# A change to a kernel

A Trainium2 kernel in Tile for eight cores. Each change is traced through the code before it is run; then its result is given, and at the end why.

## The inputs

From the reference program:

~~~python
kernel_name = 'mk_flamingo_gated_d1_seqx_r4_fad4f6'
~~~

The reference program's inputs, by name, type and shape, before any split over the cores:

~~~text
x: bfloat16 [8, 512, 256]
ctx_1024: bfloat16 [8, 512, 256]
g_xattn: bfloat16 [1]
g_ffn: bfloat16 [1]
L0_ffn_wq: bfloat16 [256, 256]
L0_ffn_wk: bfloat16 [256, 256]
L0_ffn_wv: bfloat16 [256, 256]
L0_ffn_wo: bfloat16 [256, 256]
L0_ffn_w_router: bfloat16 [256, 8]
L0_ffn_wg: bfloat16 [8, 256, 704]
L0_ffn_wu: bfloat16 [8, 256, 704]
L0_ffn_wd: bfloat16 [8, 704, 256]
L0_ffn_g1: bfloat16 [256]
L0_ffn_g2: bfloat16 [256]
~~~

## The kernel

This version passes the check below.

~~~python
import numpy as np
import ml_dtypes
import concourse.bass as bass
from concourse import mybir
from concourse import dve_ops
F = mybir.ActivationFunctionType
A = mybir.AluOpType
AX = mybir.AxisListType
BF = mybir.dt.bfloat16
F32 = mybir.dt.float32
F16 = mybir.dt.float16
U32 = mybir.dt.uint32
I32 = mybir.dt.int32
ET = mybir.EngineType
C8 = ("core_a", "core_b", "hbm")
PSUM = bass.MemoryType.PSUM
BIG = 3.0e38
RLO, RHI = 1.0e-33, 1.0e32
HS = (0, 2, 1, 3, 4, 6)
WHY = "counts and offsets of 512 picks over 8 experts: 1..256 and 0..512 by construction"
def input_shard_spec():
    return {"x": (C8, None, None), "ctx_1024": (C8, None, None)}
def _consts():
    p = np.arange(128)
    ident = np.eye(128, dtype=np.float32)
    U = (p[:, None] < p[None, :]).astype(np.float32)
    ones = np.ones((128, 128), np.float32)
    inv = 1.0 / 10000.0 ** (np.arange(0, 16, 2, dtype=np.float32) / 16)
    t = np.arange(512, dtype=np.float32)
    fr = np.einsum("i,j->ij", t, inv).astype(np.float32)
    cos, sin = np.cos(fr), np.sin(fr)
    c16 = np.concatenate([cos, cos], -1).reshape(4, 128, 16).transpose(1, 0, 2).reshape(128, 64)
    s16 = np.concatenate([-sin, sin], -1).reshape(4, 128, 16).transpose(1, 0, 2).reshape(128, 64)
    cb = np.concatenate([U, ones, c16, s16], 1).astype(ml_dtypes.bfloat16)
    i8 = np.tile(np.arange(8, dtype=np.float32), (128, 1))
    mincnt = np.tile(np.repeat(np.array([1.0, 0.0], np.float32), 8), (128, 1))
    cf = np.concatenate([i8, mincnt], 1).astype(np.float32)
    i512 = np.tile(np.arange(512, dtype=np.float16), (128, 1))
    return ident.astype(ml_dtypes.bfloat16), cb, cf, i512
def bcast(ap, dims):
    return bass.AP(ap.tensor, ap.offset, [ap.ap[0]] + list(dims))
def kernel(tc, ins, outs):
    nc = tc.nc
    V, S, T, G, SY = nc.vector, nc.scalar, nc.tensor, nc.gpsimd, nc.sync
    out = outs[0]
    idn, cbn, cfn, ion = _consts()
    idd = nc.inline_tensor(idn, name="idd")
    cbd = nc.inline_tensor(cbn, name="cbd")
    cfd = nc.inline_tensor(cfn, name="cfd")
    iod = nc.inline_tensor(ion, name="iod")
    with tc.sbuf_pool(name="sb", bufs=1) as sb, \
            tc.sbuf_pool(name="wk", bufs=2) as wk, \
            tc.sbuf_pool(name="w1", bufs=1) as w1, \
            tc.sbuf_pool(name="pp", bufs=3) as pp, \
            tc.sbuf_pool(name="xep", bufs=2) as xep, \
            tc.tile_pool(name="pss", bufs=2, space=PSUM) as pss, \
            tc.tile_pool(name="pso", bufs=1, space=PSUM) as pso, \
            tc.tile_pool(name="psm", bufs=3, space=PSUM) as psm:
        x_sb = sb.tile([128, 4, 256], BF, name="x_sb")
        c_sb = sb.tile([128, 4, 256], BF, name="c_sb")
        big = sb.tile([128, 4, 4, 16, 32], BF, name="big", tag="big")
        cp, xn, qp, kp = (big[:, i] for i in range(4))
        ident_t = sb.tile([128, 128], BF, name="ident_t")
        cf = sb.tile([128, 24], F32, name="cf")
        cb = sb.tile([128, 384], BF, name="cb")
        iota = sb.tile([128, 512], F16, name="iota")
        gx = sb.tile([128, 2], BF, name="gx")
        xs = ins["x"][0].rearrange("(t p) d -> p t d", p=128)
        cs_ = ins["ctx_1024"][0].rearrange("(t p) d -> p t d", p=128)
        SY.dma_start(out=x_sb[:, 0:1], in_=xs[:, 0:1])
        S.dma_start(out=c_sb[:, 0:2], in_=cs_[:, 0:2])
        SY.dma_start(out=c_sb[:, 2:4], in_=cs_[:, 2:4])
        S.dma_start(out=ident_t[:], in_=idd[:])
        SY.dma_start(out=x_sb[:, 1:4], in_=xs[:, 1:4])
        ident = ident_t[:]
        warm = sb.tile([128, 1], F32, name="warm")
        mh = sb.tile([128, 1], F32, name="mh")
        V.memset(warm[:], 0.0)
        S.activation(warm[:], warm[:], F.Exp)
        G.memset(mh[:], -0.5)
        def rsqrt(o, v):
            G.tensor_tensor(o, v, bcast(mh[:], [(0, v.free_size())]), A.pow)
        def flat(a):
            return a.rearrange("p t h c -> p (t h) c")
        qzs = [sb.tile([128, 4, 4, 128], BF, name=f"qz{i}") for i in range(3)]
        def qz_zero(i):
            G.memset(qzs[i][:].rearrange("p a b c -> p (a b c)").bitcast(F32), 0.0)
        S.dma_start(out=gx[:, 0:1], in_=bass.AP(ins["g_xattn"], 0, [[0, 128], [1, 1]]))
        S.dma_start(out=gx[:, 1:2], in_=bass.AP(ins["g_ffn"], 0, [[0, 128], [1, 1]]))
        tg = sb.tile([128, 2], F32, name="tg")
        S.activation(tg[:], gx[:], F.Tanh)
        va1 = sb.tile([128, 4, 16, 17], BF, name="va1")
        va2 = sb.tile([128, 4, 16, 17], BF, name="va2")
        SY.dma_start(out=cb[:], in_=cbd[:])
        SY.dma_start(out=cf[:], in_=cfd[:])
        SY.dma_start(out=iota[:], in_=iod[:])
        Umat, ones = cb[:, 0:128], cb[:, 128:256]
        cosv = cb[:, 256:320].rearrange("p (t f) -> p t f", t=4)
        sinv = cb[:, 320:384].rearrange("p (t f) -> p t f", t=4)
        iota8, mincnt = cf[:, 0:8], cf[:, 8:24]
        g12b = sb.tile([128, 2, 2], BF, name="g12b")
        SY.dma_start(out=g12b[:, 0, :], in_=ins["L0_ffn_g1"].rearrange("(k p) -> p k", p=128))
        SY.dma_start(out=g12b[:, 1, :], in_=ins["L0_ffn_g2"].rearrange("(k p) -> p k", p=128))
        g2b = sb.tile([128, 256], BF, name="g2b")
        SY.dma_start(out=g2b[:], in_=bass.AP(ins["L0_ffn_g2"], 0, [[0, 128], [1, 256]]))
        wqkv = sb.tile([128, 2, 768], BF, name="wqkv")
        for i, n in enumerate(("wq", "wk", "wv")):
            SY.dma_start(out=wqkv[:, :, i * 256:(i + 1) * 256], in_=ins["L0_ffn_" + n].rearrange("(k p) n -> p k n", p=128))
        wo = sb.tile([128, 2, 256], BF, name="wo")
        SY.dma_start(out=wo[:], in_=ins["L0_ffn_wo"].rearrange("(k p) n -> p k n", p=128))
        wr = sb.tile([128, 2, 8], BF, name="wr")
        SY.dma_start(out=wr[:], in_=ins["L0_ffn_w_router"].rearrange("(k p) n -> p k n", p=128))
        wg = sb.tile([128, 8, 2, 768], BF, name="wg")
        wu = sb.tile([128, 8, 2, 768], BF, name="wu")
        wd = sb.tile([128, 8, 6, 256], BF, name="wd")
        for e0 in range(0, 8, 4):
            es = slice(e0, e0 + 4)
            SY.dma_start(out=wg[:, es, :, 0:704], in_=ins["L0_ffn_wg"][es].rearrange("e (k p) h -> p e k h", p=128))
            SY.dma_start(out=wu[:, es, :, 0:704], in_=ins["L0_ffn_wu"][es].rearrange("e (k p) h -> p e k h", p=128))
            for e in range(e0, e0 + 4):
                SY.dma_start(out=wd[:, e, 0:5, :], in_=ins["L0_ffn_wd"][e, 0:640].rearrange("(i p) d -> p i d", p=128))
            SY.dma_start(out=wd[0:64, es, 5, :], in_=ins["L0_ffn_wd"][es, 640:704].rearrange("e p d -> p e d"))
        kT = sb.tile([128, 4, 512], BF, name="kT")
        kT2 = sb.tile([128, 4, 512], BF, name="kT2")
        st0 = sb.tile([128, 4, 6], F32, name="st0")
        mv0 = sb.tile([128, 4, 2], F32, name="mv0")
        ve0 = sb.tile([128, 4], F32, name="ve0")
        rs0 = sb.tile([128, 4], F32, name="rs0")
        def ev(E, d, src):
            (S.copy if E is S else V.tensor_copy)(d, src)
        def pad_g(src, dst, g, E):
            ps = psm.tile([128, 4, 128], BF, name="tp", tag="m")
            for t in range(4):
                T.transpose(ps[:, t, :], src[:, t, g * 4:(g + 1) * 4, :].rearrange("p a b -> p (a b)"), ident)
            ev(E, dst[:, g, :], ps[:].rearrange("p t c -> p (t c)"))
        def pad_t(src, dst, t, E, g0=0, g1=4):
            ps = psm.tile([128, 4, 128], BF, name="tp", tag="m")
            for g in range(g0, g1):
                T.transpose(ps[:, g, :], src[:, t, g * 4:(g + 1) * 4, :].rearrange("p a b -> p (a b)"), ident)
            ev(E, dst[:, g0:g1, t * 128:(t + 1) * 128], ps[:, g0:g1])
        def pad_q(src, ph, g0=0, g1=4):
            dst = qzs[ph % 3]
            t = ph % 4
            ps = psm.tile([128, 4, 128], BF, name="tp", tag="m")
            for g in range(g0, g1):
                T.transpose(ps[:, g, :], src[:, t, g * 4:(g + 1) * 4, :].rearrange("p a b -> p (a b)"), ident)
            for j in range(4):
                r = slice(32 * j, 32 * j + 32)
                V.tensor_copy(dst[r, g0:g1, j, :], ps[r, g0:g1])
        def ln0(t):
            V.bn_stats(st0[:, t, :], x_sb[:, t, :])
            V.bn_aggr(mv0[:, t, :], st0[:, t, :])
            V.tensor_scalar(ve0[:, t:t + 1], mv0[:, t, 1:2], 1e-5, None, A.add)
            rsqrt(rs0[:, t:t + 1], ve0[:, t:t + 1])
            V.tensor_scalar(xn[:, t, :, 0:16], x_sb[:, t, :].rearrange("p (h d) -> p h d", d=16), mv0[:, t, 0:1], rs0[:, t:t + 1], A.subtract, A.mult)
        def heads(a):
            return a.rearrange("p (h d) -> p h d", d=16)
        pool_start = tc.manual_schedule(engines={ET.Pool, ET.DVE, ET.PE})
        pool_start.__enter__()
        G.memset(xn[:, 0, :, 16:32], 0.0)
        qz_zero(0)
        V.memset(flat(cp)[:, :, 16:32], 0.0)
        V.memset(flat(cp)[:, :, 16:19], 1.0)
        for t in (2, 3):
            S.copy(cp[:, t, :, 0:16], heads(c_sb[:, t, :]))
        V.bn_stats(st0[:, 0, :], x_sb[:, 0, :])
        V.bn_aggr(mv0[:, 0, :], st0[:, 0, :])
        V.tensor_scalar(ve0[:, 0:1], mv0[:, 0, 1:2], 1e-5, None, A.add)
        rsqrt(rs0[:, 0:1], ve0[:, 0:1])
        for t in (0, 1):
            V.tensor_copy(cp[:, t, :, 0:16], heads(c_sb[:, t, :]))
        pad_g(cp, kT, 0, S)
        pad_g(cp, kT, 1, S)
        V.tensor_scalar(xn[:, 0, :, 0:16], heads(x_sb[:, 0, :]), mv0[:, 0, 0:1], rs0[:, 0:1], A.subtract, A.mult)
        pad_q(xn, 0, 0, 1)
        V.memset(flat(xn)[:, 16:64, 16:32], 0.0)
        G.memset(va1[:, :, :, 16:17], 1.0)
        for t in range(4):
            G.tensor_copy(va1[:, t, :, 0:16], heads(c_sb[:, t, :]))
        g12 = sb.tile([128, 2, 2], F32, name="g12")
        tgh = sb.tile([128, 1], F32, name="tgh")
        eEs = [sb.tile([128, 2, 256], BF, name=f"eE{i}") for i in range(2)]
        xes = [sb.tile([128, 2, 768], BF, name=f"xe{i}") for i in range(2)]
        eoTs = [sb.tile([128, 2, 768], BF, name=f"eoT{i}") for i in range(2)]
        ntg = sb.tile([128, 1], F32, name="ntg")
        sk = sb.tile([128, 2, 2, 512], BF, name="sk")
        sel = sb.tile([128, 2, 512], BF, name="sel")
        cnts = [sb.tile([1, 21], I32, name=f"cnt{i}") for i in range(2)]
        def pool_setup():
            qz_zero(1)
            for t in range(1, 4):
                V.bn_stats(st0[:, t, :], x_sb[:, t, :])
                V.bn_aggr(mv0[:, t, :], st0[:, t, :])
            V.tensor_scalar(ve0[:, 1:4], mv0[:, 1:4, 1], 1e-5, None, A.add)
            rsqrt(rs0[:, 1:4], ve0[:, 1:4])
            for t in range(1, 4):
                V.tensor_scalar(xn[:, t, :, 0:16], heads(x_sb[:, t, :]), mv0[:, t, 0:1], rs0[:, t:t + 1], A.subtract, A.mult)
            qz_zero(2)
            G.tensor_copy(g12[:], g12b[:])
            for k in range(2):
                G.tensor_scalar(wqkv[:, k, :], wqkv[:, k, :], g12[:, 0, k:k + 1], None, A.mult)
                G.tensor_scalar(wr[:, k, :], wr[:, k, :], g12[:, 1, k:k + 1], None, A.mult)
            G.memset(flat(qp)[:, :, 16:32], 0.0)
            G.memset(flat(kp)[:, :, 16:32], 0.0)
            G.memset(flat(kp)[:, :, 16:19], 1.0)
            G.memset(flat(qp)[:, :, 16:17], -200.0)
            G.memset(qp[0:32, 0, :, 16:17], -40.0)
            G.memset(va2[:, :, :, 16:17], 1.0)
            G.tensor_scalar(tgh[:], tg[:, 1:2], 0.5, None, A.mult)
            G.tensor_scalar(ntg[:], tg[:, 1:2], -0.5, None, A.mult)
            for i in range(2):
                G.memset(eEs[i][:], 0.0)
                G.memset(xes[i][:, :, 512:768], 0.0)
                for c, v in ((16, 1), (17, 512), (18, 2), (19, 0)):
                    G.memset(cnts[i][:, c:c + 1], v)
            G.memset(wg[:, :, :, 704:768], 0.0)
            G.memset(wu[:, :, :, 704:768], 0.0)
            G.memset(wd[64:128, :, 5, :], 0.0)
        x1 = sb.tile([128, 4, 256], F32, name="x1")
        x2 = sb.tile([128, 4, 256], F32, name="x2")
        base = sb.tile([128, 4, 256], F32, name="base")
        ll = sb.tile([128, 8, 16], F32, name="ll")
        l1, l2 = ll[:, 0:4], ll[:, 4:8]
        wbs = [sb.tile([128, 2, 2], BF, name=f"wb{i}") for i in range(2)]
        wss = [sb.tile([128, 4], F32, name=f"ws{i}") for i in range(2)]
        swTs = [sb.tile([128, 4, 256], BF, name=f"swT{i}") for i in range(2)]
        hr = sb.tile([128, 4, 256], BF, name="hr")
        mine = sb.tile([128, 4, 256], BF, name="mine")
        hhs, sss, mxs, mis = [], [], [], []
        for hf in range(2):
            hhs.append(sb.tile([128, 2, 256], F32, name=f"hh{hf}"))
            sss.append(sb.tile([128, 2], F32, name=f"ss{hf}"))
            mxs.append(sb.tile([128, 2, 8], F32, name=f"mx{hf}"))
            mis.append(sb.tile([128, 2, 8], U32, name=f"mi{hf}"))
        def steps(ph, kTs, va, oh):
            causal, t = divmod(ph, 4)
            nb = t + 1 if causal else 4
            qz = qzs[ph % 3]
            units = [(g, kt) for g in range(4) for kt in range(nb)]
            n_mm = 16 * nb
            cnt = [0]
            res = []
            for i in range(0, len(units), 2):
                box = {}
                def st(i=i, box=box):
                    ps = pss.tile([128, 2, 512], F32, name="s", tag="s")
                    box["s"] = ps
                    for u in range(2):
                        g, kt = units[i + u]
                        T.matmul(ps[:, u, :], kTs[:, g, kt * 128:(kt + 1) * 128], qz[:, g].rearrange("p j q -> p (j q)"), start=True, stop=True)
                def ex(i=i, box=box):
                    P = pp.tile([128, 2, 512], BF, name="P", tag="P")
                    box["p"] = P
                    S.activation(P[:], box["s"][:], F.Exp, scale=0.25)
                    for u in range(2):
                        if causal and units[i + u][1] == t:
                            v = bcast(P[:, u, 0:1], [(128, 4), (1, 128)])
                            G.affine_select(v, v, [[0, 4], [1, 128]], A.is_ge, 0.0, base=0, channel_multiplier=-1)
                def pv(i=i, box=box):
                    if "o" not in oh:
                        oh["o"] = pso.tile([128, 512], F32, name="o", tag="o")[:, 0:272].rearrange("p (h c) -> p h c", c=17)
                    o = oh["o"]
                    for u in range(2):
                        g, kt = units[i + u]
                        for j in range(4):
                            h = 4 * g + j
                            cnt[0] += 1
                            T.matmul(o[:, h, :], box["p"][:, u, j * 128:(j + 1) * 128], va[:, kt, h, :],
                                     start=cnt[0] == 1, stop=cnt[0] == n_mm)
                res.append([st, ex, pv, [], []])
            return res
        def x_post(t, o):
            tight = t >= 2
            rc = l1[:, t, :]
            pr = wk.tile([128, 16, 16], F32, name="pr")
            V.reciprocal(rc, o[:, :, 16])
            V.tensor_tensor(pr[:], o[:, :, 0:16], bcast(rc, [(1, 16), (0, 16)]), A.mult)
            V.scalar_tensor_tensor(x1[:, t, :], pr[:].rearrange("p a b -> p (a b)"), tg[:, 0:1], x_sb[:, t, :], A.mult, A.add)
            st = wk.tile([128, 6], F32, name="st")
            mv = wk.tile([128, 2], F32, name="mv")
            vv = wk.tile([128, 2], F32, name="vv")
            rr = wk.tile([128, 2], F32, name="rr")
            V.bn_stats(st[:], x1[:, t, :])
            V.bn_aggr(mv[:], st[:])
            V.tensor_scalar(vv[:, 0:1], mv[:, 1:2], 1.0 + 1e-6, 1e-11, A.mult, A.add)
            V.tensor_scalar(vv[:, 1:2], mv[:, 1:2], 1e-5, None, A.add)
            rsqrt(rr[:], vv[:])
            yield
            yield
            if not tight:
                yield
            xr = wk.tile([128, 256], BF, name="xr")
            V.tensor_scalar(xr[:], x1[:, t, :], mv[:, 0:1], rr[:, 0:1], A.subtract, A.mult)
            yield
            tp = psm.tile([128, 2, 128], BF, name="tp2", tag="m")
            for k in range(2):
                T.transpose(tp[:, k, :], xr[:, k * 128:(k + 1) * 128], ident)
            if not tight:
                yield
            xrT = wk.tile([128, 2, 128], BF, name="xrT")
            V.tensor_copy(xrT[:], tp[:])
            yield
            pv = psm.tile([128, 256], F32, name="pv", tag="m")
            for k in range(2):
                T.matmul(pv[:], xrT[:, k, :], wqkv[:, k, 512:768], start=k == 0, stop=k == 1)
            pq = psm.tile([128, 512], F32, name="pq", tag="m")
            for i in range(2):
                for k in range(2):
                    T.matmul(pq[:, i * 256:(i + 1) * 256], xrT[:, k, :], wqkv[:, k, i * 256:(i + 1) * 256], start=i + k == 0, stop=i + k == 2)
            yield
            pq3 = pq[:].rearrange("p (h f) -> p h f", f=16)
            t1 = w1.tile([128, 32, 16], BF, name="t1")
            t2 = w1.tile([128, 32, 16], BF, name="t2")
            c = cosv[:, t, :]
            s0, s1 = sinv[:, t, 0:8], sinv[:, t, 8:16]
            V.tensor_copy(va2[:, t, :, 0:16], heads(pv[:]))
            V.tensor_tensor(t1[:], pq3, bcast(c, [(0, 32), (1, 16)]), A.mult)
            if not tight:
                yield
            V.tensor_tensor(t2[:, :, 0:8], pq3[:, :, 8:16], bcast(s0, [(0, 32), (1, 8)]), A.mult)
            V.tensor_tensor(t2[:, :, 8:16], pq3[:, :, 0:8], bcast(s1, [(0, 32), (1, 8)]), A.mult)
            yield
            V.tensor_tensor(qp[:, t, :, 0:16], t1[:, 0:16, :], t2[:, 0:16, :], A.add)
            V.tensor_tensor(kp[:, t, :, 0:16], t1[:, 16:32, :], t2[:, 16:32, :], A.add)
            G.tensor_scalar(x2[:, t, :], x1[:, t, :], mv[:, 0:1], rr[:, 1:2], A.subtract, A.mult)
            yield
            if t == 3:
                pad_q(qp, 4 + t)
            else:
                ps = psm.tile([128, 4, 128], BF, name="tp", tag="m")
                for g in range(4):
                    T.transpose(ps[:, g, :], qp[:, t, g * 4:(g + 1) * 4, :].rearrange("p a b -> p (a b)"), ident)
                qc = wk.tile([128, 4, 128], BF, name="qc")
                V.tensor_copy(qc[:], ps[:])
                for j in range(4):
                    r = slice(32 * j, 32 * j + 32)
                    SY.dma_start(out=qzs[(4 + t) % 3][r, :, j, :], in_=qc[r])
            yield
            pad_t(kp, kT2, t, V)
        def s_post(tt, o):
            hf, t = divmod(tt, 2)
            lastt = tt == 3
            E = S if lastt else V
            hh, ss = hhs[hf], sss[hf]
            rc = l2[:, tt, :]
            ao = wk.tile([128, 256], BF, name="ao")
            V.reciprocal(rc, o[:, :, 16])
            V.tensor_tensor(heads(ao[:]), o[:, :, 0:16], bcast(rc, [(1, 16), (0, 16)]), A.mult)
            yield
            tp = psm.tile([128, 2, 128], BF, name="tp3", tag="m")
            for k in range(2):
                T.transpose(tp[:, k, :], ao[:, k * 128:(k + 1) * 128], ident)
            aoT = wk.tile([128, 2, 128], BF, name="aoT")
            ev(E, aoT[:], tp[:])
            yield
            ph = psm.tile([128, 256], F32, name="ph", tag="m")
            for k in range(2):
                T.matmul(ph[:], aoT[:, k, :], wo[:, k, :], start=k == 0, stop=k == 1)
            if lastt:
                yield
            hb = wk.tile([128, 256], BF, name="hb")
            if lastt:
                V.tensor_tensor(hb[:], ph[:], x2[:, tt, :], A.add)
            V.tensor_tensor(hh[:, t, :], ph[:], x2[:, tt, :], A.add)
            if not lastt:
                G.tensor_copy(hb[:], hh[:, t, :])
                yield
            yield
            tp = psm.tile([128, 2, 128], BF, name="tp4", tag="m")
            for k in range(2):
                T.transpose(tp[:, k, :], hb[:, k * 128:(k + 1) * 128], ident)
            sq = w1.tile([128, 256], F32, name="sq")
            if lastt:
                S.activation(sq[:], hh[:, t, :], F.Square, accum_out=ss[:, t:t + 1])
                yield
            else:
                V.tensor_tensor_reduce(sq[:], hh[:, t, :], hh[:, t, :], 1.0, 0.0, A.mult, A.add, ss[:, t:t + 1])
            hbT = wk.tile([128, 2, 128], BF, name="hbT")
            ev(E, hbT[:], tp[:])
            yield
            lp = psm.tile([128, 8], F32, name="lp", tag="m")
            for k in range(2):
                T.matmul(lp[:], hbT[:, k, :], wr[:, k, :], start=k == 0, stop=k == 1)
            if lastt:
                yield
            V.max_with_indices(mxs[hf][:, t, :], mis[hf][:, t, :], lp[:])
        def route(hf):
            hh, ss, mx, mi = hhs[hf], sss[hf], mxs[hf], mis[hf]
            ms = wk.tile([128, 2], F32, name="ms")
            V.tensor_scalar(ms[:], ss[:], 1.0 / 256, 1e-6, A.mult, A.add)
            r2 = wk.tile([128, 2], F32, name="r2")
            rsqrt(r2[:], ms[:])
            ix = wk.tile([128, 2, 2], F32, name="ix")
            V.tensor_copy(ix[:], mi[:, :, 0:2])
            cm = wk.tile([128, 2, 2, 2, 8], F32, name="cm")
            ixb = bcast(ix[:], [(2, 2), (1, 2), (0, 8)])
            i8b = bcast(iota8, [(0, 2), (0, 2), (1, 8)])
            V.tensor_tensor(cm[:, 0], i8b, ixb, A.is_equal)
            V.tensor_tensor(cm[:, 1], i8b, ixb, A.is_gt)
            mm = wk.tile([128, 2, 2, 8], BF, name="mm")
            V.tensor_tensor(mm[:], cm[:, :, :, 0, :], cm[:, :, :, 1, :], A.add)
            yield
            rp = psm.tile([128, 2, 2, 8], F32, name="rp", tag="m")
            T.matmul(rp[:, 1].rearrange("p a b -> p (a b)"), ones, mm[:, :, 0, :], start=True, stop=False)
            T.matmul(rp[:, 1].rearrange("p a b -> p (a b)"), ones, mm[:, :, 1, :], start=False, stop=True)
            for t in range(2):
                T.matmul(rp[:, 0, t, :], Umat, mm[:, 0, t, :], start=True, stop=False)
                T.matmul(rp[:, 0, t, :], ones, mm[:, 1, 0, :], start=False, stop=False)
                T.matmul(rp[:, 0, t, :], ones, mm[:, 1, 1, :], start=False, stop=t == 0)
                if t == 1:
                    T.matmul(rp[:, 0, t, :], ones, mm[:, 0, 0, :], start=False, stop=True)
            yield
            V.tensor_tensor(cnts[hf][:, 0:16], rp[0:1, 1].rearrange("p a b -> p (a b)"), mincnt[0:1, :], A.max)
            pm = wk.tile([128, 2, 2, 8], F32, name="pm")
            V.tensor_tensor(pm[:], bcast(rp[:, 0], [(8, 2), (0, 2), (1, 8)]), cm[:, 0], A.mult)
            pos = wk.tile([128, 2, 2], F32, name="pos")
            V.tensor_reduce(pos[:], pm[:], AX.X, A.add)
            df = wk.tile([128, 2], F32, name="df")
            V.tensor_tensor(df[:], mx[:, :, 0], mx[:, :, 1], A.subtract)
            V.tensor_tensor(df[:], df[:], r2[:], A.mult)
            th = wk.tile([128, 2], F32, name="th")
            S.activation(th[:], df[:], F.Tanh, scale=0.5)
            wb = wbs[hf]
            G.tensor_scalar(wb[:, 0, :], th[:], 1.0, tgh[:], A.add, A.mult)
            G.tensor_scalar(wb[:, 1, :], th[:], ntg[:], tgh[:], A.mult, A.add)
            for t in range(2):
                for k in range(2):
                    V.tensor_scalar(sk[:, k, t, :], iota[:], pos[:, t, k:k + 1], None, A.is_equal)
            yield
            for t in range(2):
                tt = hf * 2 + t
                V.scalar_tensor_tensor(hr[:, tt, :], hh[:, t, :], r2[:, t:t + 1], g2b[:], A.mult, A.mult)
            for t in range(2):
                V.tensor_tensor(sel[:, t, :], sk[:, 0, t, :], sk[:, 1, t, :], A.add)
            yield
            yield
            xe = xes[hf]
            for dk in range(2):
                xp = psm.tile([128, 512], F32, name="xp", tag="m")
                for t in range(2):
                    T.matmul(xp[:], hr[:, hf * 2 + t, dk * 128:(dk + 1) * 128], sel[:, t, :], start=t == 0, stop=t == 1)
                yield
                ev(V if dk == 0 else S, xe[:, dk, 0:512], xp[:])
        def route_w(hf):
            wb, ws, swT = wbs[hf], wss[hf], swTs[hf]
            wp = psm.tile([128, 4], F32, name="wp", tag="m")
            n = 0
            for c in range(4):
                for t in range(2):
                    for k in range(2):
                        T.matmul(wp[:, c:c + 1], sk[:, k, t, c * 128:(c + 1) * 128], wb[:, k, t:t + 1], start=n == 0, stop=n == 15)
                        n += 1
            yield
            V.tensor_copy(ws[:], wp[:])
            for t in range(2):
                tp = psm.tile([128, 4, 128], BF, name="tp5", tag="m")
                for c in range(4):
                    T.transpose(tp[:, c, :], sel[:, t, c * 128:(c + 1) * 128], ident)
                yield
                ev(S if hf == 0 else V, swT[:, :, t * 128:(t + 1) * 128], tp[:])
        def mkbase(hf):
            for t in range(2):
                tt = hf * 2 + t
                G.tensor_scalar(base[:, tt, :], hhs[hf][:, t, :], tg[:, 1:2], None, A.mult)
                G.tensor_tensor(base[:, tt, :], base[:, tt, :], x1[:, tt, :], A.add)
        flags = []
        ENG = [ET.PE, ET.DVE, ET.Activation, ET.Pool, ET.SP]
        def hidden(hf):
            xe, eoT, cnt = xes[hf], eoTs[hf], cnts[hf]
            _, v = nc.values_load_multi_w_load_instructions(cnt[0:1, 0:20 + (hf == 0)], engines=ENG, min_val=0, max_val=512,
                                                            skip_runtime_bounds_check_because=WHY)
            if hf == 0:
                flags.append(v[20])
            vals = {en: v for en in ENG}
            rP, rA, rD, rE = [], [], [], []
            for e in range(8):
                v = vals[ET.PE]
                r = T.shape_register(hf * 8 + e)
                T.move_shape([r], [[(v[16], v[e])]])
                rP.append(r)
                v = vals[ET.DVE]
                r = V.shape_register(hf * 8 + e)
                V.move_shape([r], [[(v[16], v[e]), (v[17], v[18])]])
                rD.append(r)
                r = V.shape_register(16 + hf * 8 + e)
                V.move_shape([r], [[(v[16], v[e])]])
                rE.append(r)
                v = vals[ET.Activation]
                r = S.shape_register(hf * 8 + e)
                S.move_shape([r], [[(v[16], v[e]), (v[17], v[18])]])
                rA.append(r)
            def xcopy(e):
                xE = xep.tile([128, 2, 256], BF, name="xE")
                if e == 0:
                    V.tensor_copy(xE[:], xe[:, :, bass.ds(vals[ET.DVE][8], 256)])
                else:
                    S.copy(xE[:], xe[:, :, bass.ds(vals[ET.Activation][8 + e], 256)])
                return xE
            def gu_mm(e, ip, xE):
                gu = pss.tile([128, 2, 2, 256], F32, name="gu", tag="s")
                for a, w in enumerate((wg, wu)):
                    for i in range(2):
                        for k in range(2):
                            c = (ip * 2 + i) * 128
                            T.matmul(gu[:, i, a, :].shape_from_register(rP[e]), w[:, e, k, c:c + 128],
                                     xE[:, k, :].shape_from_register(rP[e]), start=k == 0, stop=k == 1)
                sl = wk.tile([128, 3, 256], BF, name="sl")
                sp = bcast(sl[:], [(512, 2), (1, 256)])
                S.activation(sp.shape_from_register(rA[e]), gu[:, :, 0].shape_from_register(rA[e]), F.Silu)
                return gu, sp
            def mul(e, ip, hT, gu, sp):
                h_ = bcast(hT[:, HS[2 * ip]], [(512, 2), (1, 256)])
                V.custom_op(dve_ops.TENSOR_MUL_SAT, out=h_.shape_from_register(rD[e]),
                            in0=gu[:, :, 1].shape_from_register(rD[e]), in1=sp.shape_from_register(rD[e]), s0=BIG, s1=-BIG)
            def down(e, hT):
                dp = psm.tile([128, 2, 256], F32, name="dp", tag="m")
                for dk in range(2):
                    for i in range(6):
                        T.matmul(dp[:, dk, :].shape_from_register(rP[e]), wd[:, e, i, dk * 128:(dk + 1) * 128],
                                 hT[:, HS[i], :].shape_from_register(rP[e]), start=i == 0, stop=i == 5)
                return dp
            def down_ev(e, dp):
                eE = eEs[e % 2]
                for dk in range(2):
                    V.tensor_copy(eE[:, dk].shape_from_register(rE[e]), dp[:, dk].shape_from_register(rE[e]))
                if e == 7:
                    V.tensor_copy(eoT[:, :, bass.ds(vals[ET.DVE][8 + e], 256)], eE[:])
                else:
                    G.tensor_copy(eoT[:, :, bass.ds(vals[ET.Pool][8 + e], 256)], eE[:])
            units = [(e, ip) for e in range(8) for ip in range(3)]
            xE = {0: xcopy(0)}
            hT, pend, dps = {}, {}, {}
            for u in range(24 + 3):
                if u < 24:
                    e, ip = units[u]
                    if ip == 0:
                        hT[e] = wk.tile([128, 7, 256], BF, name="hT")
                    pend[u] = gu_mm(e, ip, xE[e])
                    if ip == 1 and e < 7:
                        xE[e + 1] = xcopy(e + 1)
                if u >= 1 and u - 1 in pend:
                    e, ip = units[u - 1]
                    mul(e, ip, hT[e], *pend.pop(u - 1))
                if u >= 4 and (u - 4) % 3 == 0:
                    dps[(u - 4) // 3] = down((u - 4) // 3, hT[(u - 4) // 3])
                if u >= 5 and (u - 5) % 3 == 0:
                    e = (u - 5) // 3
                    down_ev(e, dps[e])
                if u < 26:
                    yield
        def combine(hf):
            ws, swT = wss[hf], swTs[hf]
            eoT = eoTs[hf]
            eo = w1.tile([128, 4, 256], BF, name="eo")
            for cc in range(2):
                ep = psm.tile([128, 2, 256], BF, name="ep", tag="m")
                for c in range(2):
                    for dk in range(2):
                        T.transpose(ep[:, c, dk * 128:(dk + 1) * 128], eoT[:, dk, (cc * 2 + c) * 128:(cc * 2 + c + 1) * 128], ident)
                if hf == 0:
                    yield
                for c in range(2):
                    ch = cc * 2 + c
                    if cc == 0:
                        V.tensor_scalar(eo[:, ch, :], ep[:, c, :], ws[:, ch:ch + 1], None, A.mult)
                    else:
                        S.mul(eo[:, ch, :], ep[:, c, :], ws[:, ch:ch + 1])
            if hf == 0:
                yield
            for t in range(2):
                tt = hf * 2 + t
                y = psm.tile([128, 256], F32, name="y", tag="m")
                for c in range(4):
                    T.matmul(y[:], swT[:, c, t * 128:(t + 1) * 128], eo[:, c, :], start=c == 0, stop=c == 3)
                if hf == 0:
                    yield
                V.tensor_tensor(mine[:, tt, :], y[:], base[:, tt, :], A.add)
        def guard():
            ok = w1.tile([128, 128], F32, name="ok", tag="sq")
            lf = ll[:].rearrange("p a b -> p (a b)")
            V.tensor_scalar(ok[:], lf, RLO, None, A.is_ge)
            V.scalar_tensor_tensor(ok[:], lf, RHI, ok[:], A.is_le, A.mult)
            okr = wk.tile([128, 1], F32, name="okr")
            V.tensor_reduce(okr[:], ok[:], AX.X, A.add)
            okb = wk.tile([128, 1], BF, name="okb")
            V.tensor_copy(okb[:], okr[:])
            op = psm.tile([128, 1], F32, name="op", tag="m")
            T.matmul(op[0:1, :], okb[:], ones[:, 0:1], start=True, stop=True)
            V.tensor_scalar(cnts[0][:, 20:21], op[0:1, :], 16384.0, None, A.is_lt)
        def true_max(src, kTs, ph):
            causal, t = divmod(ph, 4)
            hi = (t + 1) * 128 if causal else 512
            qz = qzs[ph % 3]
            V.memset(src[:, t, :, 16:19], 0.0)
            pad_q(src, ph)
            m = wk.tile([128, 2, 16], F32, name="m")
            for h in range(16):
                g, j = divmod(h, 4)
                sp = psm.tile([128, 512], F32, name="sp", tag="m")
                T.matmul(sp[:, 0:hi], qz[:, g, j, :], kTs[:, g, 0:hi], start=True, stop=True)
                if causal:
                    dg = w1.tile([128, 128], F32, name="dg", tag="sq")
                    V.tensor_copy(dg[:], sp[:, t * 128:hi])
                    G.affine_select(dg[:], dg[:], [[-1, 128]], A.is_ge, -BIG, base=0, channel_multiplier=1)
                    V.tensor_reduce(m[:, 0, h:h + 1], dg[:], AX.X, A.max)
                    if t:
                        V.tensor_reduce(m[:, 1, h:h + 1], sp[:, 0:t * 128], AX.X, A.max)
                        V.tensor_tensor(m[:, 0, h:h + 1], m[:, 0, h:h + 1], m[:, 1, h:h + 1], A.max)
                else:
                    V.tensor_reduce(m[:, 0, h:h + 1], sp[:], AX.X, A.max)
            V.tensor_scalar(m[:, 0, :], m[:, 0, :], -1.0, None, A.mult)
            for c in (16, 17, 18):
                V.tensor_copy(src[:, t, :, c], m[:, 0, :])
                if c < 18:
                    V.tensor_tensor(m[:, 0, :], m[:, 0, :], src[:, t, :, c], A.subtract)
            pad_q(src, ph)
        def recover():
            for ph in range(8):
                causal, t = divmod(ph, 4)
                true_max(qp if causal else xn, kT2 if causal else kT, ph)
                oh = {}
                for st, ex, pv, _, _ in steps(ph, kT2 if causal else kT, va2 if causal else va1, oh):
                    st()
                    ex()
                    pv()
                for _ in (s_post if causal else x_post)(t, oh["o"]):
                    pass
            for gen in (route(0), hidden(0), route_w(0)):
                for _ in gen:
                    pass
            mkbase(0)
            for _ in route(1):
                pass
        active = []
        def drain():
            while active:
                for gen in list(active):
                    if next(gen, active) is active:
                        active.remove(gen)
        def after(*gens):
            for gen in gens:
                yield from gen
        allst = []
        for t in range(4):
            oh = {}
            st = steps(t, kT, va1, oh)
            st[-1][3].append(lambda t=t, oh=oh: active.append(x_post(t, oh["o"])))
            allst += st
        for t in range(4):
            oh = {}
            st = steps(4 + t, kT2, va2, oh)
            st[-1][3].append(lambda t=t, oh=oh: active.append(after(s_post(1, oh["o"]), route(0)) if t == 1 else s_post(t, oh["o"])))
            allst += st
        for i, g in ((0, 2), (1, 3)):
            allst[i][4].append(lambda g=g: pad_g(cp, kT, g, V))
        for i, t in ((2, 1), (6, 2), (9, 3)):
            allst[i][4].append(lambda t=t: pad_q(xn, t))
        with tc.high_priority():
            allst[0][0]()
            allst[1][0]()
        pad_q(xn, 0, 1, 2)
        pad_q(xn, 0, 2, 4)
        pool_start.__exit__(None, None, None)
        with tc.manual_schedule(engines={ET.Pool}):
            pool_setup()
        n = len(allst)
        def advance():
            for gen in list(active):
                if next(gen, active) is active:
                    active.remove(gen)
        MAN = {ET.PE, ET.DVE, ET.Activation, ET.Pool}
        with tc.manual_schedule(engines=MAN):
            for i in range(n + 1):
                if i < n:
                    allst[i][1]()
                    if i + 2 < n:
                        allst[i + 2][0]()
                    for f in allst[i][4]:
                        f()
                if i > 0:
                    allst[i - 1][2]()
                    for f in allst[i - 1][3]:
                        f()
                advance()
            chain = active.pop()
            drain()
            active.append(after(chain, route(1)))
            advance()
            guard()
            active.append(hidden(0))
            active.append(route_w(0))
            drain()
            mkbase(0)
        with tc.If(flags[0] != 0):
            recover()
        every2 = sb.tile([128, 2, 8, 512], BF, name="every", tag="big")
        everies = [every2[:, i] for i in range(2)]
        with tc.collective(replica_groups=[list(range(8))], shared_outs=[every2[:]], sems=2) as cc:
            def send(hf):
                cc.remote_dma_broadcast_einops(everies[hf], mine[:, 2 * hf:2 * hf + 2].rearrange("p t d -> p (t d)"), remote_sem=cc.sems[hf], repeat="R p f -> S p R f")
                cc.wait_inc(cc.sems[hf], 16, acquire=[everies[hf]])
            with tc.manual_schedule(engines=MAN):
                active.append(hidden(1))
                advance()
                active.append(after(combine(0), route_w(1)))
                for _ in range(8):
                    advance()
                send(0)
                mkbase(1)
                drain()
                active.append(combine(1))
                drain()
                send(1)
        for hf in range(2):
            for t in range(2):
                tt = hf * 2 + t
                (SY if t == 0 else S).dma_start(out=out[:, tt * 128:(tt + 1) * 128, :].rearrange("r p d -> p r d"), in_=everies[hf][:, :, t * 256:(t + 1) * 256])
~~~

## The check

Each version is built for the chip and then run in the instruction-level simulator with its race detector on. The run must end, and the outputs must be finite and agree with the reference within bounds. A version can fail by a data race, a semaphore race, a deadlock, NaN or inf, wrong values, a read of memory that it has not written, or a refusal by the build. The simulator fills memory that was never written with NaN and refuses most reads of bytes that still belong to an earlier tile. Tile gives a tile its slot at its first write; tiles of one tag take their slots in the order in which the code first writes them, while other ready work may be reordered; a deadlock over slots is found when the kernel is built.

## Change 1, to the kernel above

~~~diff
--- before.py
+++ after.py
@@ -586,7 +586,7 @@
             V.tensor_copy(okb[:], okr[:])
             op = psm.tile([128, 1], F32, name="op", tag="m")
             T.matmul(op[0:1, :], okb[:], ones[:, 0:1], start=True, stop=True)
-            V.tensor_scalar(cnts[0][:, 20:21], op[0:1, :], 16384.0, None, A.is_lt)
+            V.tensor_scalar(cnts[0][:, 20:21], op[0:1, :], 20000.0, None, A.is_lt)
         def true_max(src, kTs, ph):
             causal, t = divmod(ph, 4)
             hi = (t + 1) * 128 if causal else 512
~~~

### Trace

1. One hunk, in `guard()`. The threshold immediate goes from 16384.0 to 20000.0. It touches the flag `cnts[0][:, 20:21]`, computed from PSUM `op[0:1, :]`. No shape, tag, semaphore or pool changes.

2. Operand legality. The instruction is still a VectorE compare with one PSUM input, an fp32 immediate and an I32 SBUF output. 20000.0 is exact in fp32, and the Trainium skill gives instruction immediates as fp32. Nothing new arises for the build.

3. What value does the flag take? `ll` is [128, 8, 16], so `lf` has 128 entries per partition. Each `ok` is 0 or 1, so `okr` is at most 128, exact in bf16. The ones matmul sums 128 partitions: at most 128*128 = 16384. Before, the flag was 1 only if some denominator left the range. Now 16384 < 20000 always holds, so the flag is 1 on every core. `with tc.If(flags[0] != 0): recover()` is therefore always taken. The question becomes whether `recover()` gives the right state.

4. Inputs still alive? `xn`, `qp`, `kp`, `cp` lie in `big`, and `every2` shares tag "big" but is first written after the If, so they are intact. `kT`, `va1`, `x_sb` and `tg` are never overwritten. `wqkv` and `wr` are scaled in place in `pool_setup`, which `recover` does not call, so there is no double scaling.

5. First trip, ph=0: `V.memset(src[:, t, :, 16:19], 0.0)` clears the bias columns, and `pad_q` fills `qzs[0]`. Only the diagonal blocks `dst[r, g0:g1, j, :]` are written; the rest keep the zeros of `qz_zero`. For each head `sp[:, 0:512]` is one full bank, and the maximum goes to `m[:, 0, h]`. The negated maximum is split into three bf16 terms in columns 16, 17, 18. `kT` holds 1.0 in those columns from `V.memset(flat(cp)[:, :, 16:19], 1.0)`, so each score is shifted by its row's maximum. Softmax is unchanged by it, and the denominator is about 1 or more.

6. Does `x_post` disturb the next `qz`? `x_post(t)` writes `qzs[(4 + t) % 3]`, which is `qzs[(t+1) % 3]`; `true_max` for ph=t+1 then refills that same buffer. Tile orders the DMA against the copies. Harmless.

7. Middle trip, ph=4: all of `x_post(0..3)` has rewritten `qp[..., 0:16]`, `kp`, `kT2` and `va2`. The old -200 and -40 in column 16 are wiped by the memset. At t=0, hi=128; `dg` is masked where key > query, and `m[:, 1]` is not read since `if t:` is false. `kp` has ones in 16:19. Last trip, ph=7: hi=512, `dg` = `sp[:, 384:512]`, and `m[:, 1]` comes from 384 columns before use.

8. Could masked scores overflow exp, as the maximum excludes future keys? If a future score exceeds the row's maximum by about 355, `0.25*` that passes 88 and P holds inf. `G.affine_select(v, v, ...)` then replaces it by 0.0 before `pv`. The printed lines do not give the weights' scale; this stays a small risk, and not an output inf if the select is a true replacement.

9. Tail: `route(0)`, `hidden(0)`, `route_w(0)`, `mkbase(0)`, `route(1)`. `sk` and `sel` are shared by both halves; `route_w(0)` reads them before `route(1)` rewrites them, and `route_w(1)` after the If reads half 1. Counts 16..19 in `cnts` remain 1, 512, 2, 0. `flags.append(v[20])` in the second `hidden(0)` leaves `flags[0]` alone.

10. Stale data in `eEs`: `down_ev` writes only `count` columns and copies 256; later experts overwrite the excess, and the last one's excess falls at 512 and beyond in `eoT`. `combine` reads 0:512 only. Closed.

11. Order and hang: the If body was already built; its PSUM tiles and slots are unchanged. Every core takes the branch, and the collective stands after the If, outside `recover()`, so collective participation is equal either way. `send` reads `mine`, which follows from the recomputed `base`, `wss[0]` and `swTs[0]`.

12. Weighing: the change forces the slow path on every run. That path recomputes the same result with exact maxima, at more time. The riskiest new access is the masked exp of step 8, closed by the `affine_select`; next is the second use of `sk`, closed by the order in `recover()`. The forecast is a pass, with the residual risk in a rarely run branch.

Verdict before the run: it passes the check (chance of passing: 77 in 100).

### Result

The version produced NaN or inf.

~~~text
concourse.bass_interp.WorkerFailure: Worker process crashed during simulation: 6 (exit code 1)
Worker 6 raised bass_rust.NonfiniteError: dt.float32@s_3184_set:[[1024, 128], [1, 1024]]_acted has 6 nonfinite elements, 0.00457763671875%
~~~

## Trying a fix

Step 8 names this overflow: 6 nonfinite results among the 128*1024 (0.00457763671875%) of `S.activation` on `s`, likely future keys, rejected before `G.affine_select`. The new threshold forces `recover()`. The repair must bound scores before `F.Exp`; widening the maximum to future keys could underflow valid denominators.

~~~diff
--- before.py
+++ after.py
@@ -233,5 +233,5 @@
             mxs.append(sb.tile([128, 2, 8], F32, name=f"mx{hf}"))
             mis.append(sb.tile([128, 2, 8], U32, name=f"mi{hf}"))
-        def steps(ph, kTs, va, oh):
+        def steps(ph, kTs, va, oh, cap=False):
             causal, t = divmod(ph, 4)
             nb = t + 1 if causal else 4
@@ -252,4 +252,6 @@
                     P = pp.tile([128, 2, 512], BF, name="P", tag="P")
                     box["p"] = P
+                    if cap and causal:
+                        V.tensor_scalar(box["s"][:], box["s"][:], 80.0, None, A.min)
                     S.activation(P[:], box["s"][:], F.Exp, scale=0.25)
                     for u in range(2):
@@ -620,5 +622,5 @@
                 true_max(qp if causal else xn, kT2 if causal else kT, ph)
                 oh = {}
-                for st, ex, pv, _, _ in steps(ph, kT2 if causal else kT, va2 if causal else va1, oh):
+                for st, ex, pv, _, _ in steps(ph, kT2 if causal else kT, va2 if causal else va1, oh, cap=True):
                     st()
                     ex()
~~~

Allowed scores are at most about 0 after the true maximum is subtracted, so a cap of 80.0 leaves them unchanged. Future scores give at most exp(20) and are then replaced by 0.0. The cap writes fp32 PSUM in place after the matmuls, allocates nothing, and Tile orders the exponential behind it. The remaining risk is a second fault later in `recover()`, whose tail this failure may have hidden. Chance of passing: 80 in 100.

The patched version passed the check.

The run confirms that capping causal scores before `F.Exp` removes the nonfinite results and that the rest of `recover()` passes on these inputs; the patched version was not run on a chip. The patch keeps the 20000.0 threshold and only quiets the check: the values that it bounds are replaced by 0.0 in either version. It adds one VectorE instruction between matmuls and exponential for each causal pair in `recover()`. The normal path's same `Exp` stays uncapped and, in the causal phases, relies on its fixed shift.

## Why change 1 failed

The deciding rule comes from the message: a nonfinite activation result is an error even where it would be discarded. Before the change, the `Exp` in `ex` was protected because `recover()` was not taken and the normal path shifts causal scores by -200 or -40, independent of which keys a row may see.

On a chip the infinities would be replaced by 0.0 in `affine_select` before `pv` (not run), so only the checker objects.

The trace in hindsight. Step 8 found the mechanism and its arithmetic, then closed it with "`G.affine_select(v, v, ...)` then replaces it by 0.0 before `pv`". It assumed that only an inf reaching an output counts, although the check lists "NaN or inf" as a failure apart from its demand for finite outputs. Step 12 repeated that closure.

The size was called "a small risk" without weighing the constants. The normal path shifts by -200, or -40 in the first 32 query rows of the first tile, and `guard` admits reciprocals of denominators from 1.0e-33 to 1.0e32, that is, denominators from 1.0e-32 to 1.0e33. Raw scores in the hundreds are thus allowed for, and an early row sees few keys, so its visible maximum can be far below a masked score. The exact weight scale is not printed.

Steps 3, 5 and 7, on the forced branch and the maxima, hold, and the patched version passes with the branch still forced.

To carry over. When a change forces a fallback that shifts by a maximum over visible keys only, and masked scores can exceed it far enough to overflow, bound or mask them before the exponential; a mask applied afterwards does not hide an inf from this checker.
